# A change to a kernel

A Trainium2 kernel in raw Bass. Each change is traced through the code before it is run; then its result is given, and at the end why.

## The inputs

From the reference program:

~~~python
kernel_name = 'mk_recurrent_d1_jaxref_r8_ce7b84'
~~~

The reference program's inputs, by name, type and shape:

~~~text
L0_attn_x: float32 [8, 512, 128]
L0_attn_A: float32 [64, 64]
L0_attn_dt_A: float32 []
L0_attn_B_w: float32 [64, 128]
L0_attn_B_b: float32 [64]
L0_attn_C_w: float32 [64, 128]
L0_attn_C_b: float32 [64]
L0_attn_D_w: float32 [128, 64]
L0_attn_D_b: float32 [128]
L0_attn_conv_w: float32 [128, 1, 3]
L0_attn_conv_b: float32 [128]
L0_attn_gate_w: float32 [256, 128]
L0_attn_gate_b: float32 [256]
L0_attn_ln_in_g: float32 [128]
L0_attn_ln_in_b: float32 [128]
L0_attn_ln_st_g: float32 [64]
L0_attn_ln_st_b: float32 [64]
L0_ffn_ln_gamma: float32 [128]
L0_ffn_ln_beta: float32 [128]
L0_ffn_abel_w: float32 [128, 128]
L0_ffn_abel_b: float32 [128]
L0_ffn_moe_gate_w: float32 [128, 8]
L0_ffn_moe_gate_b: float32 [8]
L0_ffn_ew1: float32 [8, 128, 256]
L0_ffn_eb1: float32 [8, 256]
L0_ffn_ew2: float32 [8, 256, 128]
L0_ffn_eb2: float32 [8, 128]
L0_ffn_gens: float32 [3, 128, 128]
L0_ffn_gc_w: float32 [256, 1]
L0_ffn_gc_b: float32 [1]
~~~

## The kernel

This version passes the check below. Parts that the changes do not touch are left out, as marked.

~~~python
from contextlib import ExitStack
import concourse.bass as bass
from concourse import mybir
ALU = mybir.AluOpType
ACT = mybir.ActivationFunctionType
AX_X = mybir.AxisListType.X
F32 = mybir.dt.float32
BF16 = mybir.dt.bfloat16
I32 = mybir.dt.int32
P = 128
EPS = 1e-5
SCALE_STEPS = 5
TAYLOR = 10
UNROLL = 8
ROWS = 128
HALVES = 2
SEG = 16
ROUNDS = 5
RECORDS = 5
OUT_PLACES = 10
FIRST_STEP = 12
MAGIC_ROUNDS = 2
TOLERANCE = 1e-5
ROOT_TOLERANCE = 4e-4
NEWTON_ROUNDS = 2
ds = bass.ds
ROOT_SCALE = 0.375 ** 0.5
ROOT_MAGIC = float(0x5F3759DF - 3051435)
ROOT_LINEAR = -1.25 / ROOT_SCALE
ROOT_CONST = 1.875
MAGIC_LINEAR = -1.2512444 / ROOT_SCALE
MAGIC_CONST = 1.87624543
def build(nc, I, out):
    NB, T, H = I["L0_attn_x"].shape
    S = I["L0_attn_A"].shape[0]
    E, _, F = I["L0_ffn_ew1"].shape
# ... lines 37 to 40 left out
    L = T // SEG
# ... lines 42 to 51 left out
    assert NB * SEG == P and L % UNROLL == 0 and S == 64
    assert H == P and T % P == 0 and F % P == 0 and NROT + 1 == 4 and SUB == 4 and E == 8
    with ExitStack() as ctx:
        sems = {}
        def sem(name):
            if name not in sems:
                sems[name] = ctx.enter_context(nc.semaphore(name))
            return sems[name]
        def sb(name, shape, dt=F32):
            return ctx.enter_context(nc.sbuf_tensor(name, shape, dt))
        banks = [ctx.enter_context(nc.psum_tensor(f"bank{i}", [P, 512], F32)) for i in range(8)]
        ident = sb("ident", [P, P])
        ones = sb("ones", [P, P])
        shift = sb("shift", [P, P])
# ... lines 66 to 82 left out
        dt_col = cols[0:S, 14:15]
# ... lines 84 to 95 left out
        gc_b_row = rows[:, 2 * P + E:2 * P + E + 1]
# ... lines 97 to 146 left out
        xpad = sb("xpad", [P, L + 2, P])
        xaT = sb("xaT", [P, NB, T])
        Dv = sb("Dv", [P, L, S])
        late = sb("late", [P, NS * RW])
        Wst = late[:, 0:L * S].rearrange("p (k n) -> p k n", n=S)
        csT = late[:, L * S:2 * L * S].rearrange("p (k n) -> p k n", n=P)
        CT = xaT[:, :, 0:2 * P].rearrange("p b (m n) -> p b m n", n=P)
        Rho = sb("Rho", [P, L + 1])
# ... lines 155 to 165 left out
        XE, XT, EX, ET = (desk[:, i * 512:(i + 1) * 512].rearrange("p (m n) -> p m n", m=4) for i in range(4))
# ... lines 167 to 214 left out
        def front_sync(sp):
# ... lines 216 to 228 left out
            for half in (slice(0, S), slice(S, P)):
                load(col["ln_st_g"][half], as_col("L0_attn_ln_st_g"))
                load(col["ln_st_b"][half], as_col("L0_attn_ln_st_b"))
                load(C_b_col[half], as_col("L0_attn_C_b"))
# ... lines 233 to 237 left out
            load(gc_b_row, I["L0_ffn_gc_b"].rearrange("(a p) -> a p", a=1))
# ... lines 239 to 251 left out
        def front_gpsimd(pool):
# ... lines 253 to 261 left out
            pool.memset(ones[:, :], 1.0).then_inc(sem("ident_ready"), 1)
            pool.memset(XE[:, 3, :], 0.0).then_inc(sem("expm_zero"), 1)
            pool.memset(XT[:, 3, :], 0.0).then_inc(sem("expm_zero"), 1)
            pool.memset(quarter_col[:, :], 0.25)
            pool.memset(eps_col[:, :], EPS).then_inc(sem("zero_ready"), 1)
# ... lines 267 to 296 left out
            table(ones_where(shift[:, :], 1, ALU.not_equal))
            pool.memset(shift[:, 0:P:SEG], 0.0)
# ... lines 299 to 317 left out
            pool.tensor_copy(xpad[:, L + 1, 0:P - 1], xpad[:, 1, 1:P]).then_inc(sem("edges"), 1)
            pool.wait_ge(sem("edges"), 1)
            pool.memset(xpad[:, L + 1, SEG - 1:P:SEG], 0.0).then_inc(sem("edges"), 1)
            pool.wait_ge(sem("affine"), NB)
            pool.tensor_copy(xpad[:, 0, 1:P], xpad[:, L, 0:P - 1]).then_inc(sem("edges"), 1)
# ... lines 323 to 335 left out
        def B_product(pe, i):
# ... lines 337 to 339 left out
            elif i == 1:
                pe.wait_ge(sem("gens_squared"), 2 * SCALE_STEPS)
            elif i == 2:
                pe.wait_ge(sem("B_copied"), 1)
            else:
                pe.wait_ge(sem("B_copied"), 3)
# ... lines 346 to 351 left out
        def front_tensor(pe):
            def z_transposes(n):
# ... lines 354 to 356 left out
                elif n == 1:
# ... lines 358 to 387 left out
            def square_A(k):
                pe.wait_ge(sem("A_squared"), 2 * k + 1)
                half = slice(0, S)
                pe.matmul(banks[2][half, 0:S], ET[half, 3, half], EX[half, 3, half], start=True, stop=True)
                pe.matmul(banks[1][half, 0:S], EX[half, 3, half], ET[half, 3, half], start=True, stop=True).then_inc(sem("A_square"), 1)
            def square_gens(k):
                last = k == SCALE_STEPS - 1
# ... lines 395 to 398 left out
                for m in ((2,) if last else range(NROT)):
                    pe.matmul(banks[1][:, m * P:(m + 1) * P], ET[:, m, :], EX[:, m, :], start=True, stop=True)
                for m in range(NROT - last):
                    t = pe.matmul(banks[2][:, m * P:(m + 1) * P], EX[:, m, :], ET[:, m, :], start=True, stop=True)
                t.then_inc(sem("gens_square"), 1)
            def warm(times):
                for _ in range(times):
                    pe.matmul(banks[3][:, 0:P], ident[:, :], ident[:, :], start=True, stop=True)
            pe.wait_ge(sem("ident_ready"), 2)
            warm(14)
            pe.wait_ge(sem("expm_loaded"), 48)
            for m in range(NROT):
                pe.transpose(banks[1][:, m * P:(m + 1) * P], gens[:, m, :], ident[:, :])
            pe.transpose(banks[1][0:S, 384:384 + S], A_in, ident[0:S, 0:S])
# ... lines 413 to 419 stand in the diff
                if i >= 2:
                    pe.wait_ge(sem("taylor"), i - 1)
                pe.matmul(o[:, :], whole_idents[:, 0, :], whole_idents[:, k - 1, :].unsqueeze(1).broadcast_to([P, 4, P]), start=True, stop=False)
                if i:
                    pe.wait_ge(sem("taylor"), i)
                for m in range(4):
                    t = pe.matmul(o[:, m * P:(m + 1) * P], XT[:, m, :], EX[:, m, :] if i else ident[:, :], start=False, stop=(m == 3))
                t.then_inc(sem("taylor_product"), 1)
                if i < 3:
                    warm(3)
                elif i == 3:
                    pe.wait_ge(sem("matrices_loaded"), 80)
                    for j in range(2):
                        pe.transpose(banks[0][:, j * P:(j + 1) * P], gate_w[:, j, :], ident[:, :])
                    for j in range(2):
                        pe.transpose(banks[0][:, 2 * P + j * S:2 * P + (j + 1) * S], BC_w[:, j, :], ident[0:S, 0:S])
                    pe.transpose(banks[0][:, 384:512], D_w[:, :, :].rearrange("p j n -> p (j n)"), ident[:, :]).then_inc(sem("small_T"), 1)
                elif i == 4:
                    pe.wait_ge(sem("weights_loaded"), 16 * N_W)
                    pe.transpose(banks[7][:, 464:464 + E], eb2[:, :], ident[0:E, 0:E])
# ... lines 440 to 446 stand in the diff
                        router(i - 6)
            pe.wait_ge(sem("taylor"), TAYLOR)
            for m in range(4):
                t = pe.transpose(banks[1][:, m * P:(m + 1) * P], EX[:, m, :], ident[:, :])
            t.then_inc(sem("exp_T"), 1)
            z_transposes(6)
            router(4)
            square_A(0)
            z_transposes(7)
# ... lines 456 to 475 left out
            pe.matmul(banks[6][:, 288:288 + 2 * HALVES * E], ones[:, :], places[:, :, :, Q - 1:NS:Q], start=True, stop=True).then_inc(sem("counted"), 1)
# ... lines 477 to 483 left out
            t.then_inc(sem("scan_bias"), 1)
            B_product(pe, 0)
            square_gens(3)
            ew2_transposes(0)
            ew2_transposes(1)
            square_gens(4)
            ew2_transposes(2)
            ew2_transposes(3)
            pe.wait_ge(sem("gens_squared"), 2 * SCALE_STEPS)
            pe.matmul(banks[1][:, 0:P], ET[:, 1, :], EX[:, 2, :], start=True, stop=True).then_inc(sem("rot"), 1)
# ... lines 494 to 500 stand in the diff
        def late_tensor(pe, t):
            def ew2_rotation(e):
                if e == 0:
                    pe.wait_ge(sem("ew2T_copied"), 4)
                    pe.wait_ge(sem("rot_copied"), 3)
                elif e == 1:
                    pe.wait_ge(sem("B_copied"), 2)
                else:
                    pe.wait_ge(sem("ew2r_ready"), e - 1)
# ... lines 510 to 521 left out
        def front_scalar(act):
            xr = I["L0_attn_x"].rearrange("b (q k) h -> (b q) k h", k=L)
# ... lines 524 to 560 left out
            def gens_copies(k):
                last = k == SCALE_STEPS - 1
                act.wait_ge(sem("gens_square"), k + 1)
                m = slice(2 if last else 0, NROT)
                act.copy(EX[:, m, :], banks[1][:, m.start * P:NROT * P].rearrange("p (m n) -> p m n", n=P)).then_inc(sem("gens_squared"), 1)
                m = NROT - last
# ... lines 567 to 574 left out
            series(2)
            act.wait_ge(sem("var_ready"), 2)
            act.activation(tmp, tmp2, ACT.Sqrt, bias=eps_col[:, :]).then_inc(sem("std_ready"), 1)
            series(3)
            act.wait_ge(sem("small_T"), 1)
            act.copy(gate_wT[:, :, :], banks[0][:, 0:2 * P].rearrange("p (j h) -> p j h", j=2))
            act.copy(B_wT[:, :], banks[0][:, 2 * P:2 * P + S]).then_inc(sem("small_copied"), 1)
            act.copy(C_wT[:, 0, :], banks[0][:, 2 * P + S:2 * P + 2 * S])
            act.copy(C_wT[:, 1, :], banks[0][:, 2 * P + S:2 * P + 2 * S])
            act.wait_ge(sem("D_zero"), 1)
# ... lines 585 to 591 stand in the diff
            for i in range(4, TAYLOR):
                if i > 4:
                    series(i)
                affine(i - 4)
                normed(i - 4)
            act.wait_ge(sem("exp_T"), 1)
            act.copy(ET[:, :, :], banks[1][:, :].rearrange("p (m n) -> p m n", m=4)).then_inc(sem("A_squared"), 1)
            act.wait_ge(sem("half_columns"), 1)
            affine(6)
            normed(6)
# ... lines 602 to 644 left out
        def late_scalar(act, t):
# ... lines 646 to 653 left out
            elif t in (EB2_AT + 2, EB2_AT + 4):
# ... lines 655 to 660 left out
        def B_copy(dve, i):
            g = group_order[i]
            dve.wait_ge(sem("B_proj"), i + 1)
            dve.tensor_tensor(Dv[:, g * 8:g * 8 + 8, :], B_bank(i)[:, :].rearrange("p (k n) -> p k n", n=S),
                              bias_all[:, 2, :].unsqueeze(1).broadcast_to([P, 8, S]), ALU.add).then_inc(sem("B_copied"), 1)
# ... lines 666 to 669 left out
        def front_vector(dve):
# ... lines 671 to 686 left out
            def neighbours(n):
                if n == NB - 1:
                    dve.wait_ge(sem("edges"), 2)
                elif n == 0:
# ... lines 691 to 712 left out
            def norm_statistics(part):
# ... lines 714 to 722 left out
                elif part == 1:
# ... lines 724 to 735 left out
            dve.tensor_reduce(first_col[:, :], ident[:, 0:P:SEG], AX_X, ALU.add)
            for c in range(2):
                dve.tensor_copy(pick[:, c, :].rearrange("k (a i) -> k a i", a=4),
                                ident[0:S, 32 * c:32 * c + 32].unsqueeze(1).broadcast_to([S, 4, 32]))
            dve.tensor_scalar(center[:, :], ident[0:S, 0:S], -1.0 / S, None, ALU.add)
            for n in range(4):
                stats(n)
            dve.wait_ge(sem("expm_in"), 1)
            dve.wait_ge(sem("expm_zero"), 2)
            dve.tensor_copy(dt_col, banks[2][0:S, 0:1]).then_inc(sem("dt"), 1)
# ... lines 746 to 752 stand in the diff
                norm_statistics(part)
            for n in range(4):
                z_tile(n)
            dve.wait_ge(sem("weights_loaded"), 16 * N_W)
            dve.tensor_scalar(conv_w1, conv_w[:, 1:2], 1.0, None, ALU.add).then_inc(sem("half_columns"), 1)
            for n in range(4, NB):
                z_tile(n)
            dve.tensor_scalar(bias_src[:, 0, :], ones[0:S, :], col["B_b"][0:S], None, ALU.mult)
            dve.tensor_scalar(bias_src[:, 1, :], ones[0:S, :], col["ln_st_b"][0:S], None, ALU.mult)
# ... lines 762 to 821 left out
            dve.wait_ge(sem("scan_bias"), 1)
# ... lines 823 to 831 left out
        def late_vector(dve, t):
# ... lines 833 to 846 left out
                                  tile_at[:, :, :].unsqueeze(3).broadcast_to([P, HALVES, HALF_TILES, E - 1]), ALU.is_le).then_inc(sem("tile_table"), 1)
            elif t == TILES_AT + 1:
                dve.wait_ge(sem("tile_table"), 1)
                dve.tensor_reduce(expert_f[:, :, :], past, AX_X, ALU.add).then_inc(sem("tile_table"), 1)
            elif t == TILES_AT + 2:
                dve.wait_ge(sem("tile_table"), 2)
                dve.tensor_copy(expert_of[:, :], expert_f[:, :, :].rearrange("p h t -> p (h t)")).then_inc(sem("tiles_known"), 1)
            elif t == BIAS_AT:
                dve.wait_ge(sem("scan_biases"), 3)
# ... lines 856 to 862 stand in the diff
            dve.wait_ge(sem("mean_drive"), 2)
            square(dve, q_now, kept_old).then_inc(sem("norm"), 1)
            dve.wait_ge(sem("norm"), 1)
            first_guess(dve, 1)
            cubic(dve, y_now, z_now, y_now, "root", 1, MAGIC_LINEAR, MAGIC_CONST)
            dve.wait_ge(sem("root"), 1)
            dve.tensor_scalar(start_now, kept_old, y_now, None, ALU.mult).then_inc(sem("state"), 1)
        ring = sb("ring", [P, UNROLL, S])
        rs = sb("rs", [P, UNROLL])
        wT = sb("wT", [P, S])
        roots = sb("roots", [P, 4])
        q_now, y_now, z_now, w_now = (roots[:, i:i + 1] for i in range(4))
        guess = sb("guess", [P, 2, L + 1])
        guess_scale, guess_eps = guess[:, 0], guess[:, 1]
# ... lines 877 to 882 stand in the diff
        secant = sb("secant", [P, 5])
        x_square, x_inverse, x_dot, x_offset, x_factor = (secant[:, i:i + 1] for i in range(5))
        gaps = sb("gaps", [P, S + L])
        below = sb("below", [P, S + L])
        close = sb("close", [P, 1])
        close1 = sb("close1", [1, 1])
        agreed = sb("agreed", [1, 1], I32)
        HALF = UNROLL // 2
        PER = L + 1
        PER0 = L - FIRST_STEP + 1
        BASE = PER0 + (ROUNDS - 1) * PER
# ... lines 894 to 900 stand in the diff
            return Wst[:, k, :] if r == ROUNDS - 1 else ring[:, k % UNROLL, :]
        def cubic(dve, out, z, y, name, count, linear=ROOT_LINEAR, const=ROOT_CONST):
            dve.scalar_tensor_tensor(out=w_now, in0=z, scalar=linear, in1=z, op0=ALU.add, op1=ALU.mult).then_inc(sem("root_w"), 1)
            dve.wait_ge(sem("root_w"), count)
            dve.scalar_tensor_tensor(out=out, in0=w_now, scalar=const, in1=y, op0=ALU.add, op1=ALU.mult).then_inc(sem(name), 1)
        def square(dve, q, prev):
            return dve.tensor_tensor_reduce(sqj[:, :], prev, prev, ROOT_SCALE / S, ROOT_SCALE * EPS, ALU.mult, ALU.add, q)
        def first_guess(dve, count):
            dve.tensor_scalar(y_now.bitcast(I32), q_now.bitcast(I32), -0.5, ROOT_MAGIC, ALU.mult, ALU.add).then_inc(sem("root_y"), 1)
# ... lines 910 to 923 stand in the diff
                   .then_inc(sem("norm"), 1)
                dve.wait_ge(sem("norm"), turn)
                if r < ROUNDS - NEWTON_ROUNDS:
                    cubic(dve, rho, z, rho, "root", turn)
                else:
                    dve.scalar_tensor_tensor(out=rho, in0=z, scalar=1.5, in1=rho, op0=ALU.add, op1=ALU.mult).then_inc(sem("root"), 1)
        def vector_step(dve, r, k, while_waiting):
# ... lines 931 to 942 stand in the diff
                dve.tensor_tensor(state(r, k), psY, Dv[:, k, :], ALU.add).then_inc(sem("state"), 1)
                return
            root(dve, r, k, prev)
            while_waiting()
            dve.wait_ge(sem("root"), roots_before(r) + k - first)
            if r == 0 and k in (2 * 8, 3 * 8):
                dve.wait_ge(sem("B_copied"), k // 8)
# ... lines 950 to 974 stand in the diff
                dve.wait_ge(sem("secant"), 7 * (r - 2) + 7)
                if r == 2:
                    dve.tensor_copy(new_old, psN)
                dve.wait_ge(sem("secant"), 7 * (r - 2) + 6)
# ... lines 979 to 995 stand in the diff
                dve.tensor_tensor_reduce(sqk[:, :], secant_x, secant_x, 1.0, 1e-30, ALU.mult, ALU.add, x_square).then_inc(sem("secant"), 1)
            elif k == 4:
                dve.wait_ge(sem("secant"), 7 * (r - 2) + 2)
                dve.reciprocal(x_inverse, x_square).then_inc(sem("secant"), 1)
            elif k == 5:
                dve.tensor_tensor_reduce(sqk[:, :], secant_x, secant_y, 1.0, 0.0, ALU.mult, ALU.add, x_dot).then_inc(sem("secant"), 1)
            elif k == 6:
                dve.wait_ge(sem("secant"), 7 * (r - 2) + 4)
                dve.wait_ge(sem("secant"), 7 * (r - 2) + 3)
                dve.scalar_tensor_tensor(out=x_offset, in0=x_dot, scalar=-1.0, in1=x_inverse, op0=ALU.mult, op1=ALU.mult).then_inc(sem("secant"), 1)
            elif k == 7 and r == 2:
                dve.tensor_copy(kept_old, secant_y).then_inc(sem("kept"), 1)
        def vector_check(dve):
            dve.tensor_scalar(gaps[:, S:S + L], z_all[:, 1:L + 1], -2.0 * TOLERANCE / ROOT_TOLERANCE, -TOLERANCE / ROOT_TOLERANCE, ALU.mult, ALU.add)\
               .then_inc(sem("gap"), 1)
            dve.memset(ends[:, :], 0.0).then_inc(sem("cleared"), 1)
            dve.wait_ge(sem("gap"), 2)
            dve.tensor_scalar(below[:, :], gaps[:, :], TOLERANCE, None, ALU.is_le).then_inc(sem("check"), 1)
            dve.wait_ge(sem("check"), 1)
            dve.scalar_tensor_tensor(out=gaps[:, :], in0=gaps[:, :], scalar=-TOLERANCE, in1=below[:, :], op0=ALU.is_ge, op1=ALU.mult).then_inc(sem("check"), 1)
            dve.wait_ge(sem("check"), 2)
            dve.tensor_reduce(close[:, 0:1], gaps[:, :], AX_X, ALU.min).then_inc(sem("close"), 1)
        def vector_verdict(dve):
            dve.wait_ge(sem("close"), 2)
# ... lines 1020 to 1027 stand in the diff
                    q = slice(32 * a, 32 * a + 32)
# ... lines 1029 to 1035 stand in the diff
            def step(turn, count, prev, u, d):
                dve.wait_ge(sem("state"), turn)
                dve.transpose(wT[:, :], prev).then_inc(sem("state_T"), 1)
                exact_root(count, prev, rs[:, u:u + 1])
                dve.wait_ge(sem("product"), turn)
                dve.scalar_tensor_tensor(out=ring[:, u, :], in0=psY, scalar=rs[:, u:u + 1], in1=d, op0=ALU.mult, op1=ALU.add)\
                   .then_inc(sem("state"), 1)
            def exact_root(count, prev, out):
                square(dve, q_now, prev).then_inc(sem("exact"), 1)
                dve.wait_ge(sem("exact"), 8 * count - 7)
                dve.tensor_scalar(y_now.bitcast(I32), q_now.bitcast(I32), -0.5, ROOT_MAGIC, ALU.mult, ALU.add).then_inc(sem("exact"), 1)
                dve.wait_ge(sem("exact"), 8 * count - 6)
                dve.scalar_tensor_tensor(out=z_now, in0=y_now, scalar=y_now, in1=q_now, op0=ALU.mult, op1=ALU.mult).then_inc(sem("exact"), 1)
                dve.wait_ge(sem("exact"), 8 * count - 5)
                dve.scalar_tensor_tensor(out=w_now, in0=z_now, scalar=ROOT_LINEAR, in1=z_now, op0=ALU.add, op1=ALU.mult).then_inc(sem("exact"), 1)
                dve.wait_ge(sem("exact"), 8 * count - 4)
                dve.scalar_tensor_tensor(out=x_dot, in0=w_now, scalar=ROOT_CONST, in1=y_now, op0=ALU.add, op1=ALU.mult).then_inc(sem("exact"), 1)
                dve.wait_ge(sem("exact"), 8 * count - 3)
                dve.scalar_tensor_tensor(out=z_now, in0=x_dot, scalar=x_dot, in1=q_now, op0=ALU.mult, op1=ALU.mult).then_inc(sem("exact"), 1)
                dve.wait_ge(sem("exact"), 8 * count - 2)
                dve.scalar_tensor_tensor(out=w_now, in0=z_now, scalar=ROOT_LINEAR, in1=z_now, op0=ALU.add, op1=ALU.mult).then_inc(sem("exact"), 1)
# ... lines 1057 to 1059 left out
            def stored(j, u):
                first = u + 1 - HALF
                part = slice(first, u + 1)
                dve.wait_ge(sem("state"), at + j * UNROLL + u + 2)
                dve.tensor_copy(Wst[:, ds(j * UNROLL + first, HALF), :], ring[:, part, :]).then_inc(sem("stored"), 1)
                dve.tensor_copy(Rho[:, ds(j * UNROLL + first, HALF)], rs[:, part]).then_inc(sem("stored"), 1)
            at = BASE + r * PER
            dve.wait_ge(sem("cleared"), 1)
            dve.wait_ge(sem("state"), at)
            dve.tensor_copy(ring[:, UNROLL - 1, :], ends[:, :]).then_inc(sem("state"), 1)
            dve.wait_ge(sem("state"), at + 1)
            dve.transpose(wT[:, :], ring[:, UNROLL - 1, :]).then_inc(sem("state_T"), 1)
            dve.memset(rs[:, 0:1], 1.0)
            dve.wait_ge(sem("product"), at + 1)
            dve.tensor_tensor(ring[:, 0, :], psY, Dv[:, 0, :], ALU.add).then_inc(sem("state"), 1)
            for k in range(1, UNROLL):
                if k == HALF:
                    dve.wait_ge(sem("stored"), r * (2 * L // HALF) + 2)
                step(at + k + 1, r * L + k, ring[:, k - 1, :], k, Dv[:, k, :])
                if k % HALF == HALF - 1:
                    stored(0, k)
            with dve.Fori(1, L // UNROLL) as j:
                for u in range(UNROLL):
                    if u % HALF == 0:
                        dve.wait_ge(sem("stored"), r * (2 * L // HALF) + j * 4 + 2 * (u // HALF))
                    dve.wait_ge(sem("state"), at + j * UNROLL + u + 1)
                    dve.tensor_copy(ends[:, :], Dv[:, ds(j * UNROLL + u, 1), :].squeeze(1)).then_inc(sem("d_copied"), 1)
                    dve.wait_ge(sem("d_copied"), r * (L - UNROLL) + (j - 1) * UNROLL + u + 1)
                    step(at + j * UNROLL + u + 1, r * L + j * UNROLL + u, ring[:, (u - 1) % UNROLL, :], u, ends[:, :])
                    if u % HALF == HALF - 1:
                        stored(j, u)
            last = ring[:, UNROLL - 1, :]
            dve.wait_ge(sem("state"), at + PER)
            exact_root((r + 1) * L, last, Rho[:, L:L + 1])
            dve.tensor_scalar(ends[:, :], last, Rho[:, L:L + 1], None, ALU.mult).then_inc(sem("state_T"), 1)
            dve.wait_ge(sem("product"), at + PER)
            dve.wait_ge(sem("stored"), (r + 1) * (2 * L // HALF))
            dve.tensor_copy(ends[:, :], psN).then_inc(sem("cleared"), 1)
            dve.wait_ge(sem("cleared"), r + 2)
# ... lines 1099 to 1105 stand in the diff
            settled = eng.value_load(agreed[0:1, 0:1], min_val=0, max_val=1)
            with eng.If(settled < 1):
                if one_round is not None:
                    with eng.Fori(0, SEG) as r:
                        one_round(eng, r)
                redo(eng)
            eng.end_ifs()
        bank_in, bank_pre, bank_side = banks[5], banks[6], banks[7]
        gates = gi.rearrange("p b (s h) -> p b s h", s=SUB)
        abel = xT.rearrange("p b (s h) -> p b s h", s=SUB)
        outb = abel
        neg_half = sb("neg_half", [P, P])
        STEPS = (L - FIRST_STEP) + (ROUNDS - 1) * L
        def round_of(t):
            r, k = divmod(t + FIRST_STEP, L)
            return r, k, t + 1 + r
        LAST = STEPS - L
# ... lines 1123 to 1159 left out
        def factor_part(dve, n, part):
# ... lines 1161 to 1165 left out
            elif part == 1:
# ... lines 1167 to 1177 left out
        def value_part(dve, n, i):
# ... lines 1179 to 1185 left out
            elif s == 0:
# ... lines 1187 to 1222 left out
        def vector_mix(dve, n, t):
# ... lines 1224 to 1227 left out
            elif at == 2:
# ... lines 1229 to 1232 left out
            elif at == 4:
# ... lines 1234 to 1236 left out
            elif n >= SUMMED:
                if 5 <= at < 4 + SUB:
                    summed_part(dve, n, at - 4)
                elif at == 10:
                    gate_part(dve, n)
            elif first <= t < end:
                for i in range((t - first) * VALUES_PER_STEP, min((t - first + 1) * VALUES_PER_STEP, 3 * SUB)):
                    value_part(dve, n, i)
            elif t == end + 2:
                silu_part(dve, n)
            elif t == end + 3:
                gate_part(dve, n)
        def scalar_mix(act, n, t):
# ... lines 1250 to 1260 left out
            elif n >= SUMMED and at == -1:
                act.wait_ge(sem("mixed"), n - SUMMED + 1)
                x_rows(0, 2)
            elif n >= SUMMED and at == 0:
                x_rows(2, SUB)
            elif t == MIX_AT[n] + 2:
                act.wait_ge(sem("factor"), factors_before(n) + 2)
                act.activation(th, u, ACT.Tanh).then_inc(sem("mix_tanh"), 1)
            elif n >= SUMMED and at == 8:
# ... lines 1270 to 1275 left out
            elif n < SUMMED and t == value_steps(n)[1]:
# ... lines 1277 to 1282 left out
        def normalise(eng, again, n):
            r = Rho[:, n * SUB + 1:(n + 1) * SUB + 1]
            eng.tensor_tensor(state_rows(n), state_rows(n), r.unsqueeze(2).broadcast_to([P, SUB, S]), ALU.mult).then_inc(sem("normalised"), 1)
        def normalise_rows(act, n):
            act.wait_ge(sem("root"), roots_before(ROUNDS - 1) + (n + 1) * SUB)
            for q in range(n * SUB, (n + 1) * SUB):
                t = act.activation(Wst[:, q, :], Wst[:, q, :], ACT.Identity, scale=Rho[:, q + 1:q + 2])
# ... lines 1290 to 1330 left out
        def store(sp, again, n):
            sp.wait_ge(sem("final_rows"), NB * again + n + 1)
            sp.dma_start(out.rearrange("b (q k) h -> (b q) k h", k=L)[:, n * SUB:(n + 1) * SUB, :], outb[:, n]).then_inc(sem("out_stored"), 16)
# ... lines 1334 to 1362 left out
        with nc.Block() as block:
            @block.tensor
            def _(pe):
# ... lines 1366 to 1420 left out
                    for j in range(2):
                        t = pe.matmul(o, ident[:, :], pulls[:, n % 4, s, j, 0:P], start=False, stop=(j == 1))
                    if s == SUB - 1:
                        t.then_inc(sem("summed"), 1)
                def keep_warm(times, bank):
                    for _ in range(times):
                        pe.matmul(banks[bank][:, :], ones_all3[:, :], bias_all3[:, 1, :].unsqueeze(1).broadcast_to([P, SUB, P]), start=True, stop=True)
                front_tensor(pe)
                pe.wait_ge(sem("bias3_ready"), 1)
                pe.wait_ge(sem("sort_tables"), 1)
# ... lines 1431 to 1439 stand in the diff
                        pe.wait_ge(sem("ew2r_ready"), E)
                        pe.wait_ge(sem("B_copied"), NB // 2)
                    if t > LAST_SLOT and t not in C_AT and tail_at(t, 6) is None and tail_at(t, 9) is None and summed_at(t) is None:
                        if t >= MIX_AT[NB - 1]:
                            pe.wait_ge(sem("ffn"), SUMMED + 1)
                        keep_warm(4, 4 if MIX_AT[SUMMED] <= t < MIX_AT[NB - 1] else 1)
                    if t in SLOT_AT:
                        j = SLOT_AT[t]
                        if 2 <= j < TILES + 2:
# ... lines 1449 to 1464 left out
                    if n is not None:
                        state_transposes(pe, 0, n)
                    n = tail_at(t, 9)
                    if n is not None:
                        ssm_product(pe, 0, n)
                    if k == L - 1:
                        if 0 < r < ROUNDS - 1:
                            pe.wait_ge(sem("abel_rows"), sum(at <= t for at in ROWS_AT))
                            if r < 3:
# ... lines 1474 to 1482 stand in the diff
                pe.wait_ge(sem("close"), 1)
                pe.transpose(psF, close[:, 0:1], ident[:, :]).then_inc(sem("close"), 1)
                ssm_product(pe, 0, NB - 1)
                fallback(pe, tensor_round, tensor_redo)
            @block.scalar
            def _(act):
                def C_rows(n):
                    act.wait_ge(sem("C_proj"), n + 1)
                    for a in range(2):
                        half = slice(a * S, (a + 1) * S)
                        t = act.activation(CT[half, n, :, :], bank_side[half, :].rearrange("p (m a h) -> p m a h", m=2, a=2)[:, :, a, :],
                                           ACT.Identity, bias=C_b_col[half])
# ... lines 1495 to 1549 left out
                        C_rows(C_AT[t])
                    for n in range(NB):
                        scalar_mix(act, n, t)
                    n = tail_at(t, 5)
                    if n is not None and n < NB - 1:
                        normalise_rows(act, n)
                    n = tail_at(t, 6)
                    if n is not None:
                        state_affine(act, 0, n)
                fallback(act, None, scalar_redo)
# ... lines 1560 to 1565 stand in the diff
                    n = tail_at(t, 8)
                    if n is not None:
                        scaled_by_C(dve, 0, n)
                    n = tail_at(t, 11)
                    if n is not None:
                        gated_ssm(dve, 0, n)
                    n = tail_at(t, 12)
                    if n is not None:
                        residual(dve, 0, n)
                front_vector(dve)
                first_start(dve)
                for t in range(STEPS):
                    r, k, turn = round_of(t)
                    vector_step(dve, r, k, lambda: while_waiting(t))
                    secant_part(dve, r, k)
                    if k == L - 1:
# ... lines 1582 to 1597 left out
            def _(pool):
# ... lines 1599 to 1621 left out
                    pool.wait_ge(sem("rows_copied_out"), g + 1)
                    pool.indirect_dma_start(token_rows[h], bass.IndirectOffsetOnAxis(ap=token_rows_i[:, g:g + 1], axis=0), rows_out[:, g % OUT_PLACES, :], None)\
                        .then_inc(sem(f"rows_out{g % OUT_PLACES}"), 16)
                front_gpsimd(pool)
                pool.wait_ge(sem("rows_cleared"), 16 * HALVES)
                pool.wait_ge(sem("weights_ready"), 1)
                pool.wait_ge(sem("slots_ready"), 1)
                for i in range(SCATTER_LEAD):
                    scatter(i)
                sent = SCATTER_LEAD
# ... lines 1632 to 1643 stand in the diff
                    if j is not None and j < TILES and j % CHUNK == 0:
                        row_numbers(j // CHUNK)
            @block.sync
            def _(sp):
                def fetch(g):
                    e = sp.value_load(expert_of[0:1, g:g + 1], min_val=0, max_val=E - 1)
                    if g >= RECORDS:
                        sp.wait_ge(sem("rows_done"), g - RECORDS + 1)
                    sp.dma_start(record[:, g % RECORDS], experts[:, ds(e, 1), :].squeeze(1)).then_inc(sem(f"record{g % RECORDS}"), 16)
                def load_rows(c):
# ... lines 1654 to 1707 left out
    arrays, I = {}, {}
# ... lines 1709 to 1713 left out
        I[name] = nc.dram_tensor(f"in_{name}", a.shape, _mybir.dt.from_np(a.dtype), kind="ExternalInput").ap()
# ... lines 1715 to 1718 left out
~~~

## The check

Each version is built for the chip and then run in the instruction-level simulator with its race detector on. The run must end, and the outputs must be finite and agree with the reference within bounds. A version can fail by a data race, a semaphore race, a deadlock, NaN or inf, wrong values, a read of memory that it has not written, or a refusal by the build. The simulator fills memory that was never written with NaN and refuses most reads of bytes that still belong to an earlier tile.

## Change 1, to the kernel above

~~~diff
--- before.py
+++ after.py
@@ -413,7 +413,7 @@
             pe.matmul(banks[2][0:S, 0:1], ones[0:1, 0:S], dt_row, start=True, stop=True).then_inc(sem("expm_in"), 1)
             warm(8)
             pe.wait_ge(sem("expm_zero"), 3)
-            pe.wait_ge(sem("expm_arg"), 1)
+            pe.wait_ge(sem("dt"), 2)
             for i in range(TAYLOR):
                 k = TAYLOR - i
                 o = series_bank(i)
@@ -440,7 +440,7 @@
                     pe.transpose(banks[7][:, 480:480 + E * K], eb1_rows[:, :], ident[0:E * K, 0:E * K])
                     pe.matmul(banks[7][:, 0:2 * P], ones[0:1, :], gc_w_row, start=True, stop=True)
                     pe.matmul(banks[7][:, 2 * P:2 * P + E], ones[0:1, :], mgb_row, start=True, stop=True)
-                    pe.matmul(banks[7][:, 2 * P + E:2 * P + E + 1], ones[0:1, :], gc_b_row, start=True, stop=True).then_inc(sem("rows_all"), 1)
+                    pe.matmul(banks[7][:, 2 * P + E:2 * P + E + 1], ones[0:1, :], gc_b_row, start=True, stop=True).then_inc(sem("small_T"), 1)
                 if i >= 4:
                     z_transposes(i - 4)
                     if i >= 6:
@@ -494,7 +494,7 @@
             pe.wait_ge(sem("B_copied"), 1)
             for k in range(8, 16, 2):
                 t = pe.matmul(banks[6][:, 320:320 + 2 * S], ones[:, :], Dv[:, k:k + 2, :].rearrange("p k n -> p (k n)"), start=(k == 8), stop=(k == 14))
-            t.then_inc(sem("drive_sum"), 1)
+            t.then_inc(sem("scan_bias"), 1)
             pe.wait_ge(sem("rot_copied"), 1)
             pe.matmul(banks[1][:, P:2 * P], ET[:, 0, :], R23[:, :], start=True, stop=True).then_inc(sem("rot"), 1)
             B_product(pe, 1)
@@ -585,7 +585,7 @@
             act.copy(D_wT[0:S, 0, :], banks[0][0:S, 384:512])
             act.copy(D_wT[S:P, 1, :], banks[0][S:P, 384:512]).then_inc(sem("small_copied"), 1)
             series(4)
-            act.wait_ge(sem("rows_all"), 1)
+            act.wait_ge(sem("small_T"), 2)
             act.copy(bcast[:, :], banks[7][:, 0:2 * P + E + 1]).then_inc(sem("rows_copied"), 1)
             act.copy(experts[:, :, F + K * W:F + K * W + K], banks[7][:, 480:480 + E * K].rearrange("p (e k) -> p e k", e=E))
             act.copy(eb2T[:, :], banks[7][:, 464:464 + E]).then_inc(sem("rows_copied"), 1)
@@ -746,7 +746,7 @@
             half = 0.5 ** SCALE_STEPS
             dve.tensor_scalar(XT[:, 0:3, :], banks[1][:, 0:384].rearrange("p (m n) -> p m n", m=3), half, None, ALU.mult)
             dve.wait_ge(sem("dt"), 1)
-            dve.tensor_scalar(XT[0:S, 3, 0:S], banks[1][0:S, 384:384 + S], dt_col, half, ALU.mult, ALU.mult).then_inc(sem("expm_arg"), 1)
+            dve.tensor_scalar(XT[0:S, 3, 0:S], banks[1][0:S, 384:384 + S], dt_col, half, ALU.mult, ALU.mult).then_inc(sem("dt"), 1)
             for n in range(4, NB):
                 stats(n)
             for part in range(3):
@@ -856,7 +856,7 @@
                 dve.wait_ge(sem("B_copied"), NB // 2)
                 dve.tensor_tensor(Dv[:, 0, :], Dv[:, 0, :], bias_all[:, 1, :], ALU.subtract).then_inc(sem("B_copied"), 1)
         def first_start(dve):
-            dve.wait_ge(sem("drive_sum"), 1)
+            dve.wait_ge(sem("scan_bias"), 2)
             dve.tensor_scalar(start_now, banks[6][:, 320:320 + S], 1.0 / (8 * P), None, ALU.mult).then_inc(sem("mean_drive"), 1)
             dve.wait_ge(sem("mean_drive"), 1)
             dve.scalar_tensor_tensor(out=kept_old, in0=banks[6][:, 320 + S:320 + 2 * S], scalar=1.0 / (8 * P), in1=start_now, op0=ALU.mult, op1=ALU.add).then_inc(sem("mean_drive"), 1)
@@ -877,6 +877,7 @@
         z_all = sb("z_all", [P, L + 1])
         sqj = sb("sqj", [P, S])
         sqk = sb("sqk", [P, S])
+        start_raw = sb("start_raw", [P, S])
         ends = sb("ends", [P, S])
         starts = sb("starts", [P, 5, S])
         start_now, new_old, kept_old, secant_x, secant_y = (starts[:, i] for i in range(5))
@@ -894,7 +895,7 @@
         def turns(r):
             return PER0 + (r - 1) * PER if r else 0
         def roots_before(r):
-            return PER0 + (r - 1) * L if r else 1
+            return PER0 + (r - 1) * L + (r >= MAGIC_ROUNDS) if r else 1
         psY, psS, psF = banks[0][:, 0:S], banks[0][:, S:3 * S], banks[0][0:1, 3 * S:3 * S + P]
         psN, psN2, psK = banks[0][:, S:2 * S], banks[0][:, 2 * S:3 * S], banks[6][:, 0:S]
         def state(r, k):
@@ -910,14 +911,20 @@
             dve.wait_ge(sem("root_y"), count)
             dve.scalar_tensor_tensor(out=z_now, in0=y_now, scalar=y_now, in1=q_now, op0=ALU.mult, op1=ALU.mult).then_inc(sem("root_z"), 1)
             dve.wait_ge(sem("root_z"), count)
+        def raw_start(r):
+            return banks[(1, 6)[r - 1]][:, 0:S]
+        def earlier_start(r):
+            return banks[(1, 6)[r - 1]][:, S:2 * S]
+        def magic_root(dve, rho, prev, turn):
+            square(dve, q_now, prev).then_inc(sem("norm"), 1)
+            dve.wait_ge(sem("norm"), turn)
+            first_guess(dve, turn)
+            cubic(dve, rho, z_now, y_now, "root", turn, MAGIC_LINEAR, MAGIC_CONST)
         def root(dve, r, k, prev):
             turn = roots_before(r) + k - (0 if r else FIRST_STEP)
             rho = Rho[:, k:k + 1]
             if r < MAGIC_ROUNDS:
-                square(dve, q_now, prev).then_inc(sem("norm"), 1)
-                dve.wait_ge(sem("norm"), turn)
-                first_guess(dve, turn)
-                cubic(dve, rho, z_now, y_now, "root", turn, MAGIC_LINEAR, MAGIC_CONST)
+                magic_root(dve, rho, prev, turn)
             else:
                 z = z_all[:, k:k + 1]
                 dve.tensor_tensor_reduce(sqj[:, :], prev, prev, guess_scale[:, k:k + 1], guess_eps[:, k:k + 1], ALU.mult, ALU.add, z)\
@@ -931,12 +938,23 @@
             first = 0 if r else FIRST_STEP
             turn = turns(r) + k - first + 1
             prev = state(r, k - 1) if k > first else start_now
+            if k == 0 and r in (1, 2):
+                dve.wait_ge(sem("product"), turn - 1)
+                dve.transpose(wT[:, :], raw_start(r)).then_inc(sem("state_T"), 1)
+                dve.tensor_copy(start_raw[:, :], raw_start(r)).then_inc(sem("state"), 1)
+                dve.wait_ge(sem("state"), turn)
+                magic_root(dve, Rho[:, 0:1], start_raw[:, :], roots_before(r))
+                while_waiting()
+                if r == 1:
+                    dve.wait_ge(sem("B_copied"), 5)
+                dve.wait_ge(sem("root"), roots_before(r))
+                dve.wait_ge(sem("product"), turn)
+                dve.scalar_tensor_tensor(out=state(r, 0), in0=psY, scalar=Rho[:, 0:1], in1=Dv[:, 0, :], op0=ALU.mult, op1=ALU.add).then_inc(sem("state"), 1)
+                return
             dve.wait_ge(sem("state"), turn)
             dve.transpose(wT[:, :], prev).then_inc(sem("state_T"), 1)
             if k == first:
                 while_waiting()
-                if r == 1:
-                    dve.wait_ge(sem("B_copied"), 5)
                 if r == ROUNDS - 1:
                     dve.wait_ge(sem(f"scattered{HALVES - 1}"), 16 * 2 * Q)
                 dve.wait_ge(sem("product"), turn)
@@ -950,25 +968,27 @@
             dve.wait_ge(sem("product"), turn)
             dve.scalar_tensor_tensor(out=state(r, k), in0=psY, scalar=Rho[:, k:k + 1], in1=Dv[:, k, :],
                                      op0=ALU.mult, op1=ALU.add).then_inc(sem("state"), 1)
+        def next_guesses(dve, r):
+            unit = ROOT_SCALE if r + 1 < ROUNDS - NEWTON_ROUNDS else -0.5
+            dve.scalar_tensor_tensor(out=guess_scale[:, 1:], in0=Rho[:, 1:], scalar=unit / S, in1=Rho[:, 1:], op0=ALU.mult, op1=ALU.mult)
+            dve.scalar_tensor_tensor(out=guess_eps[:, 1:], in0=Rho[:, 1:], scalar=unit * EPS, in1=Rho[:, 1:], op0=ALU.mult, op1=ALU.mult)\
+               .then_inc(sem("guess"), 1)
         def vector_boundary(dve, r):
             turn = turns(r + 1)
             last = state(r, L - 1)
+            if r < 2:
+                if r == 1:
+                    dve.wait_ge(sem("state"), turn)
+                    root(dve, r, L, last)
+                return
             dve.wait_ge(sem("state"), turn)
             root(dve, r, L, last)
             dve.wait_ge(sem("root"), roots_before(r + 1))
             dve.tensor_scalar(ends[:, :], last, Rho[:, L:L + 1], None, ALU.mult).then_inc(sem("state_T"), 1)
-            if MAGIC_ROUNDS - 1 <= r < ROUNDS - 1:
-                unit = ROOT_SCALE if r + 1 < ROUNDS - NEWTON_ROUNDS else -0.5
-                dve.scalar_tensor_tensor(out=guess_scale[:, 1:], in0=Rho[:, 1:], scalar=unit / S, in1=Rho[:, 1:], op0=ALU.mult, op1=ALU.mult)
-                dve.scalar_tensor_tensor(out=guess_eps[:, 1:], in0=Rho[:, 1:], scalar=unit * EPS, in1=Rho[:, 1:], op0=ALU.mult, op1=ALU.mult)\
-                   .then_inc(sem("guess"), 1)
+            if r < ROUNDS - 1:
+                next_guesses(dve, r)
             dve.wait_ge(sem("product"), turn)
-            if r < 2:
-                dve.tensor_copy(kept_old if r == 0 else secant_y, psN2)
-                if r == 1:
-                    dve.tensor_copy(new_old, psN)
-                dve.tensor_copy(start_now, psN).then_inc(sem("state"), 1)
-            elif r < ROUNDS - 1:
+            if r < ROUNDS - 1:
                 dve.wait_ge(sem("secant"), 7 * (r - 2) + 5)
                 dve.tensor_tensor_reduce(sqk[:, :], secant_x, psN2, x_inverse, x_offset, ALU.mult, ALU.add, x_factor).then_inc(sem("secant"), 1)
                 dve.tensor_tensor(secant_y, psN, new_old, ALU.subtract).then_inc(sem("secant"), 1)
@@ -979,17 +999,26 @@
                 dve.scalar_tensor_tensor(out=start_now, in0=secant_y, scalar=x_factor, in1=psN, op0=ALU.mult, op1=ALU.add).then_inc(sem("state"), 1)
             else:
                 dve.tensor_tensor(gaps[:, 0:S], psN, start_now, ALU.subtract).then_inc(sem("gap"), 1)
-            if MAGIC_ROUNDS - 1 <= r < ROUNDS - 1:
+            if r < ROUNDS - 1:
                 dve.wait_ge(sem("guess"), r - MAGIC_ROUNDS + 2)
         def secant_part(dve, r, k):
+            if r == 2 and k == 0:
+                dve.wait_ge(sem("guess"), 1)
+            if r in (1, 2):
+                if k == 1:
+                    dve.tensor_scalar(start_now if r == 1 else new_old, start_raw[:, :], Rho[:, 0:1], None, ALU.mult).then_inc(sem("kept"), 1)
+                elif k == 4:
+                    dve.wait_ge(sem("kept"), 3 * r - 1)
+                    dve.tensor_copy(kept_old if r == 1 else secant_y, earlier_start(r)).then_inc(sem("kept"), 1)
             if r not in (2, 3):
                 return
+            if r == 2:
+                k -= 4
             if k == 1 and r == 3:
-                dve.wait_ge(sem("kept"), 2)
+                dve.wait_ge(sem("kept"), 8)
                 dve.tensor_copy(secant_y, psK).then_inc(sem("kept"), 1)
             elif k == 2:
-                if r == 3:
-                    dve.wait_ge(sem("kept"), 3)
+                dve.wait_ge(sem("kept"), 6 if r == 2 else 9)
                 dve.tensor_tensor(secant_x, secant_y, kept_old, ALU.subtract).then_inc(sem("secant"), 1)
             elif k == 3:
                 dve.wait_ge(sem("secant"), 7 * (r - 2) + 1)
@@ -1020,8 +1049,8 @@
             dve.tensor_reduce(close1[:, 0:1], psF, AX_X, ALU.min).then_inc(sem("check"), 1)
             dve.wait_ge(sem("check"), 3)
             dve.tensor_copy(agreed[:, :], close1[:, 0:1]).then_inc(sem("agreed"), 1)
-        def tensor_step(pe, turn):
-            pe.wait_ge(sem("state_T"), turn)
+        def tensor_step(pe, turn, raw_starts):
+            pe.wait_ge(sem("state_T"), turn - raw_starts)
             pe.sem_inc(sem("tick"), 1)
             for c in range(2):
                 for a in range(4):
@@ -1029,7 +1058,7 @@
                     t = pe.matmul(psY[q], wT[q, 32 * c:32 * c + 32], Mrep[q, c, :], start=(c == 0), stop=(c == 1))
             t.then_inc(sem("product"), 1)
         def tensor_boundary(pe, turn):
-            pe.wait_ge(sem("state_T"), turn)
+            pe.wait_ge(sem("state_T"), turn - 2)
             pe.matmul(psN, shift[:, :], ends[:, :], start=True, stop=True)
             pe.matmul(psN2, shift2[:, :], ends[:, :], start=True, stop=True).then_inc(sem("product"), 1)
         def vector_round(dve, r):
@@ -1099,7 +1128,7 @@
         def tensor_round(pe, r):
             with pe.Fori(0, L // UNROLL) as j:
                 for u in range(UNROLL):
-                    tensor_step(pe, BASE + r * PER + j * UNROLL + u + 1)
+                    tensor_step(pe, BASE + r * PER + j * UNROLL + u + 1, 2)
             tensor_boundary(pe, BASE + r * PER + PER)
         def fallback(eng, one_round, redo):
             eng.wait_ge(sem("agreed"), 1)
@@ -1431,9 +1460,14 @@
                 pe.wait_ge(sem("weights_loaded"), 16 * N_W)
                 for t in range(STEPS):
                     r, k, turn = round_of(t)
-                    tensor_step(pe, turn)
+                    tensor_step(pe, turn, min(r, 2))
                     if r == ROUNDS - 2 and k == 0:
                         pe.matmul(psK, shift[:, :], start_now, start=True, stop=True).then_inc(sem("kept"), 1)
+                    if r in (1, 2) and k == 2:
+                        pe.wait_ge(sem("kept"), 3 * r - 2)
+                        pe.matmul(earlier_start(r), shift[:, :], start_now if r == 1 else new_old, start=True, stop=True).then_inc(sem("kept"), 1)
+                    elif r in (1, 2) and k == 6:
+                        pe.wait_ge(sem("kept"), 3 * r)
                     late_tensor(pe, t)
                     if t == FIRST_SLOT:
                         pe.wait_ge(sem("eb2_parts"), 1)
@@ -1474,9 +1508,13 @@
                                 pe.wait_ge(sem("abel"), sum(at <= t for at in ABEL_AT))
                         if r == 0:
                             pe.wait_ge(sem("ew2r_ready"), E)
-                        warm_bank = (2, 6, 6, 6, 1)[r]
+                        warm_bank = (2, 7, 6, 6, 1)[r]
                         keep_warm(3, warm_bank)
-                        tensor_boundary(pe, turn + 1)
+                        if r < 2:
+                            pe.wait_ge(sem("state"), turns(r + 1))
+                            pe.matmul(raw_start(r + 1), shift[:, :], state(r, L - 1), start=True, stop=True).then_inc(sem("product"), 1)
+                        else:
+                            tensor_boundary(pe, turn + 1)
                         keep_warm(5 if r < ROUNDS - 1 else 3, warm_bank)
                 state_transposes(pe, 0, NB - 1)
                 ssm_product(pe, 0, NB - 2)
@@ -1560,6 +1598,9 @@
             @block.vector
             def _(dve):
                 def while_waiting(t):
+                    if round_of(t)[0:2] == (2, 0):
+                        dve.wait_ge(sem("root"), roots_before(2) - 1)
+                        next_guesses(dve, 1)
                     late_vector(dve, t)
                     for n in range(NB):
                         vector_mix(dve, n, t)
@@ -1632,12 +1673,12 @@
                 for t in range(STEPS):
                     r, k, turn = round_of(t)
                     j = SLOT_AT.get(t - 1)
-                    paced = sem("state_T") if r < MAGIC_ROUNDS else sem("product")
+                    paced, pace = (sem("state_T"), turn - r) if r < MAGIC_ROUNDS else (sem("product"), turn)
                     if j is not None and 3 <= j:
-                        pool.wait_ge(paced, turn)
+                        pool.wait_ge(paced, pace)
                         rows_back(j - 3)
                     for _ in range(SCATTERS_AT.get(t, 0)):
-                        pool.wait_ge(paced, turn)
+                        pool.wait_ge(paced, pace)
                         scatter(sent)
                         sent += 1
                     j = SLOT_AT.get(t)
~~~

### Trace

1. Hunks in order.
- `expm_arg` is replaced by a second count of `dt`, `rows_all` by `small_T` 2, and `drive_sum` by `scan_bias` 2.
- New SBUF `start_raw` [P,S] fp32, 256 bytes per partition.
- `roots_before` gains 1 for r ≥ 2.
- `raw_start(r)`/`earlier_start(r)` are columns 0:64 and 64:128 of bank 1 (r=1) and bank 6 (r=2). `magic_root` is factored out.
- `vector_step` has a new branch at k=0 for r in (1,2). `next_guesses` is factored out. `vector_boundary` shrinks for r<2.
- `secant_part` has new `kept` counts, and the r=2 work is shifted by 4.
- `state_T` waits become turn − raw_starts, `tensor_boundary` turn − 2, and the fallback passes 2.
- The PE loop gains the earlier-start matmul (k=2), a `kept` wait (k=6), warm bank 7 for r=1 and the raw boundary matmul.
- `while_waiting` runs `next_guesses(dve, 1)` at (2,0). Pool pacing becomes turn − r.

2. Merged semaphores. `dt`: the `dt_col` copy gives 1, DVE waits 1, the XT write gives 2, and PE waits 2. The XT rows 0:3 write sits earlier on the same DVE queue, which is strict FIFO, and its bytes were covered by the same later increment before. `small_T`: PE increments at i=3 and again after the row matmuls, and ScalarE waits 1, then 2; matmuls complete in program order. `scan_bias`: PE increments twice, and DVE waits 1 then 2. Each has a single producing engine in the printed lines.

3. Constants. NB·16=128 gives NB=8; `[n * SUB]` slices over NB give L=32. PER0=21, PER=33, BASE=153. turns(1..4)=21, 54, 87, 120.

4. `state` counts. `first_start` gives 1. Round 0 runs k=12..31, turns 1..20, so `state` ends at 21. PE waits `turns(1)`=21, multiplies `state(0,31)`=ring 7, and lifts `product` 20→21. DVE at (1,0) has turn 22 and waits `product` ≥ 21. It transposes, and the `start_raw` copy gives `state` 22, then `wait_ge(state, 22)`. The final write gives 23. At k=31 turn 53 gives 54. PE waits 54, `product` becomes 54, and (2,0) with turn 55 waits 54. Its copy gives 55 and the result 56. k=31 gives 87; the r=2 boundary waits 87. Round 4 ends at 153=BASE, as the fallback expects. No cycle: the boundary matmul needs only a finished state.

5. `state_T` counts. Round 0 gives 20. (1,0) gives 21 = 22−1, and round 1 ends at 52. (2,0) gives 53 = 55−2; round 2 ends at 84, and `ends` gives 85 = 87−2. Round 3 starts at 86 = 88−2. Fallback: 151 = 153−2, so +2 holds there too. Pool in round 1 uses turn−1, which matches.

6. Roots. Is any count short now that the r=0 boundary root has gone? `first_start` is 1; round 0 k=13..31 gives 2..20. (1,0) uses `roots_before(1)`=21, which is next. Round 1 k=1..31 gives 22..52; its boundary root, k=32, gives 53. (2,0) uses 21+32+1=54. Round 2 continues from 55 to 86 = `roots_before(3)`. `norm`, `root_y`, `root_z` and `root_w` follow the same calls through magic use. Closed by the `(r >= MAGIC_ROUNDS)` term.

7. Guess. `next_guesses(dve,1)` waits `root` ≥ 53, so Rho[1..32] are all round 1 values; (2,0) only writes Rho[:,0]. `secant_part(2,0)` waits `guess` 1 before k=1 reads `guess_scale[:,1]` and overwrites Rho. The r=2 and r=3 waits need 2 and 3, produced by their boundaries. Column 0 of the guesses is never read, since r≥3 begins at k=0 through the `k == first` path.

8. `kept`. r=1: DVE k=1 writes `start_now`, giving 1. PE k=2 waits 1 and gives 2. DVE k=4 waits 2 and gives 3, and PE k=6 waits 3. r=2: 4, PE waits 4, 5, DVE waits 5, 6, PE waits 6. The shifted k=2, actual k=6, waits 6 for `secant_x`. The shifted k=7, actual k=11, gives 7. PE (3,0) gives 8 after a `state_T` that follows the copy on DVE's queue. DVE waits 8, gives 9, waits 9. Within each round the increments from two engines alternate behind waits up to 6, 3 and 4 are both DVE's and come in order, and 8 follows a later DVE increment, so no substitute increment meets a wait. PE's k=6 wait needs only DVE k=4, hence no deadlock.

9. Values. Formerly start = shift·(last·Rho_L), now shift·last times the root of that row. The shift moves rows, so both agree; zeroed segment heads give q = ROOT_SCALE·EPS > 0, finite, and product 0. `kept_old` formerly was shift2·ends of round 0; now it is shift·start of round 1, the same thing. `secant_y` and `new_old` likewise for round 2. The r=2 boundary reads `new_old`, written at (2,1), and `start_now` is rewritten there. In rounds 1 and 2 the k=0 result is psY·Rho0 + Dv0, with `B_copied` 5 still waited in round 1.

10. Operands. The DVE transpose reads one fp32 PSUM tensor and writes SBUF; the copy likewise. `scalar_tensor_tensor` has only psY in PSUM. The matmul reads SBUF ring, `start_now` or `new_old` and writes PSUM. `start_raw` is written before all reads, with the `state` wait between write and first read.

11. WAR. Can `wT` be rewritten under PE's last step? `product` ≥ 21 or 54 comes after it. `ring[7]` is read by the raw matmul; DVE rewrites it at k=7, far beyond that wait. `start_raw` is next rewritten only in round 2.

12. Bank 1. At the end of round 0 PE waits `ew2r_ready` E before warming and writing `raw_start(1)`, so the rotation work is finished. PE's next write there in printed code is `earlier_start(1)`, behind `kept` 1, which DVE raises after the copy. DVE's read at k=4 follows `kept` 2, and PE k=6 waits for it. After (1,0)'s `state_T` PE could go on while the copy still reads bank 1, but `tensor_step` writes bank 0. Whether `late_tensor` or slot work writes bank 1 in k=0..5 lies in left-out lines.

13. Bank 6 in round 2. Warm traffic at the end of round 1 moves from 6 to 7, so `keep_warm(5, ...)` after the raw matmul does not overwrite or collide with DVE's read. That is needed and done. For r=0 the warm bank is 2 against raw bank 1. The post-boundary r=2 warm in bank 6 follows PE's `kept` 6. `bank_pre` is bank 6 and its users' timing is left out.

14. Bank 7 warm at t=51. ScalarE reads `bank_side` in `C_rows`; the times in `C_AT` are left out. The boundary already waits `abel_rows` and `abel` there. No printed line shows an overlap.

15. Weighing. All counts balance through the fallback, and values are algebraically unchanged. The riskiest new access is DVE's read of `raw_start(2)` in bank 6 beside PE traffic; the change of `warm_bank` to 7 and the `kept` waits close the printed part. A bank conflict in left-out scheduling, banks 1, 6 or 7, is the remaining possibility. The forecast is a pass.

Verdict before the run: it passes the check (chance of passing: 77 in 100).

### Result

The version passed the check. It also gave the right result on a Trainium2 chip.

## Why change 1 passed

A near version failed with a semaphore race:

~~~text
SemaphoreRace: PE (I-713) waits for semaphore $153 state >= 21, which can be met by DVE (I-5183) (incremented it to 21) and also by DVE (I-5185) (incremented it to 22): on hardware the wait may pass after either.
~~~

From that version to this one (the hunks that bear on the fault; 3 others are left out):

~~~diff
--- before.py
+++ after.py
@@ -942,6 +942,6 @@
                 dve.wait_ge(sem("product"), turn - 1)
                 dve.transpose(wT[:, :], raw_start(r)).then_inc(sem("state_T"), 1)
-                dve.tensor_copy(start_raw[:, :], raw_start(r)).then_inc(sem("raw_copied"), 1)
-                dve.wait_ge(sem("raw_copied"), r)
+                dve.tensor_copy(start_raw[:, :], raw_start(r)).then_inc(sem("state"), 1)
+                dve.wait_ge(sem("state"), turn)
                 magic_root(dve, Rho[:, 0:1], start_raw[:, :], roots_before(r))
                 while_waiting()
@@ -978,6 +978,4 @@
             last = state(r, L - 1)
             if r < 2:
-                dve.sem_inc(sem("state_T"), 1)
-                dve.sem_inc(sem("state"), 1)
                 if r == 1:
                     dve.wait_ge(sem("state"), turn)
@@ -1052,6 +1050,6 @@
             dve.wait_ge(sem("check"), 3)
             dve.tensor_copy(agreed[:, :], close1[:, 0:1]).then_inc(sem("agreed"), 1)
-        def tensor_step(pe, turn):
-            pe.wait_ge(sem("state_T"), turn)
+        def tensor_step(pe, turn, raw_starts):
+            pe.wait_ge(sem("state_T"), turn - raw_starts)
             pe.sem_inc(sem("tick"), 1)
             for c in range(2):
@@ -1463,5 +1461,5 @@
                 for t in range(STEPS):
                     r, k, turn = round_of(t)
-                    tensor_step(pe, turn)
+                    tensor_step(pe, turn, min(r, 2))
                     if r == ROUNDS - 2 and k == 0:
                         pe.matmul(psK, shift[:, :], start_now, start=True, stop=True).then_inc(sem("kept"), 1)
~~~

The weak place is the boundary after rounds 0 and 1. PE waits `state` ≥ `turns(r + 1)`, 21 and then 54, before its raw matmul reads `state(r, L - 1)`. The last step's `scalar_tensor_tensor` brings `state` to 21 or 54. The next increment is the `start_raw` copy, behind `dve.wait_ge(sem("product"), turn - 1)`. `product` reaches 21 or 54 only through that matmul, issued after PE's wait, so no later increment can meet the wait.

The near version kept the count with a bare `dve.sem_inc(sem("state"), 1)` in `vector_boundary`, with no wait between it and the last step. The message says the wait for 21 can be met by I-5183 (to 21) or I-5185 (to 22). By the counts these are the last state write of round 0, which brings `state` to 21, and that bare increment, the next one to `state` on DVE; the message itself ties no id to a line. The PSUM page states that the sequencer waits only for dispatch of earlier engine instructions, so such an increment may precede the write. PE could then read row 31 too early.

This version puts the increment on the copy. The bare `state_T` increment is gone too, which `turn - raw_starts` makes good: 22 − 1 = 21 in round 1, 55 − 2 = 53 in round 2. The deciding rule comes from the message, with the page giving the hardware reason.

The trace in hindsight. Step 4 decided it: PE waits 21, lifts `product` to 21, and only then can DVE's copy raise `state` to 22. It orders the increments to 21 and to 22, the two counts that the near message names, though the step speaks of a cycle and never asks whether another increment could meet the wait. Recounting gives the same `state`, `state_T`, `root`, `guess` and `kept` values in steps 4 to 8. Steps 12, 13 and 14 left users of banks 1, 6 and 7 open on lines left out. The simulator pass shows no conflict among those accesses in the checked run. The separate chip run gave the right result, which shows no harm there but does not prove every timing.

To carry over. When a boundary instruction is removed and its semaphore count made up elsewhere, check that the substitute increment is ordered after the consumer's wait for the previous count, or after the increments that this wait counts.
